# A change to a kernel

A Trainium2 kernel in raw Bass. Each change is traced through the code before it is run; then its result is given, and at the end why.

## The inputs

The reference program's inputs, by name, type and shape:

~~~text
x: float32 [2, 64, 64, 256]
L0_conv_Wq: float32 [256, 256]
L0_conv_Wk: float32 [256, 256]
L0_conv_Wv1: float32 [256, 256]
L0_conv_Wv2: float32 [256, 256]
L0_conv_Wo: float32 [256, 256]
L0_conv_ln_agg_g: float32 [256]
L0_conv_ln_agg_b: float32 [256]
L0_conv_W1: float32 [256, 512]
L0_conv_b1: float32 [512]
L0_conv_W2: float32 [512, 256]
L0_conv_b2: float32 [256]
L0_conv_ln_out_g: float32 [256]
L0_conv_ln_out_b: float32 [256]
L1_conv_mh_in_w: float32 [1160, 256]
L1_conv_mh_conv_w: float32 [640, 1, 4]
L1_conv_mh_conv_b: float32 [640]
L1_conv_mh_dt_bias: float32 [8]
L1_conv_mh_A_log: float32 [8]
L1_conv_mh_D: float32 [8]
L1_conv_mh_norm_w: float32 [512]
L1_conv_mh_out_w: float32 [256, 512]
L1_conv_mv_in_w: float32 [1160, 256]
L1_conv_mv_conv_w: float32 [640, 1, 4]
L1_conv_mv_conv_b: float32 [640]
L1_conv_mv_dt_bias: float32 [8]
L1_conv_mv_A_log: float32 [8]
L1_conv_mv_D: float32 [8]
L1_conv_mv_norm_w: float32 [512]
L1_conv_mv_out_w: float32 [256, 512]
L1_conv_fc_w: float32 [256, 1024]
L1_conv_fc_b: float32 [256]
~~~

## The kernel

This version passes the check below. Parts that the changes do not touch are left out, as marked.

~~~python
from contextlib import ExitStack
import concourse.bass as bass
from concourse import mybir
F32 = mybir.dt.float32
F32R = mybir.dt.float32r
ALU = mybir.AluOpType
ACT = mybir.ActivationFunctionType
AX_X = mybir.AxisListType.X
P = 128
BANK = 512
B, N, E = 2, 64, 256
H = 8
DK = E // H
PAIRS = H // 2
TOK = B * N * N
KT = E // P
# ... lines 17 to 20 left out
SPLIT = (("hi", "hi"), ("lo", "hi"), ("hi", "lo"))
# ... lines 22 to 32 left out
L = 64
CHUNK = 512
TT = CHUNK // P
SEQS = CHUNK // L
NCHUNK = TOK // CHUNK
A_LOG_MAX = 80.0
def need(eng, sem, value):
    if isinstance(value, int) and value <= 0:
        return
    eng.wait_ge(sem, value)
def need_apart(eng, passed, *waits):
    for sem, value in waits:
        need(eng, sem, value)
    eng.sem_inc(passed, 1)
class Tools:
    def __init__(self, nc, ctx, tag):
        self.nc, self.ctx, self.tag = nc, ctx, tag
    def sb(self, name, shape, dt=F32):
        return self.ctx.enter_context(self.nc.sbuf_tensor(f"{self.tag}_{name}", shape, dt))
    def banks(self, n=8):
        return [self.ctx.enter_context(self.nc.psum_tensor(f"{self.tag}_bank{i}", [P, BANK], F32)) for i in range(n)]
    def sem(self, name):
        return self.nc.alloc_semaphore(name=f"{self.tag}_{name}")
class Chain:
    def __init__(self, eng, sem, base=0):
        self.eng, self.sem, self.base, self.n = eng, sem, base, 0
    def mark(self, ins):
        self.n += 1
        ins.then_inc(self.sem, 1)
    def value(self):
        return self.base + self.n
    def wait(self):
        self.eng.wait_ge(self.sem, self.value())
    def link(self, ins):
        self.mark(ins)
        self.wait()
def make_identity(pool, ident, sem):
    pool.memset(ident[:, :], 0.0).then_inc(sem, 1)
# ... lines 71 to 218 stand in the diff
    DD = 22
    M = 32
    LB = 4
    NG = N // LB
    KL = 8
    JB = 4
# ... lines 225 to 230 stand in the diff
        bank = t_.banks(NB)
        X_ = [ctx.enter_context(nc.psum_tensor(f"att_x{u}", [P, BANK], F32)) for u in range(2)]
# ... lines 233 to 253 stand in the diff
        o_copied, o_stored = sem("o_copied"), [sem(f"o_stored{u}") for u in range(2)]
# ... lines 255 to 266 stand in the diff
        NORM_AT = {m + 1: k for m, k in INVERT_AT.items()}
        TURN_AT = {m + 1 + h: 2 * k + h for m, k in NORM_AT.items() for h in range(2)}
# ... lines 269 to 274 stand in the diff
                    sp.dma_start(q[b * 64:(b + 1) * 64, :],
                                 qk_dram[n * 64:(n + 1) * 64, b * N * N:(b + 1) * N * N]).then_inc(q_loaded, 16)
            def load_k(n, c):
                need(sp, scored, n * NG + (c - 1) * (KL // LB))
                for b in range(B):
                    for h2 in range(2):
# ... lines 281 to 287 stand in the diff
                    sp.dma_start(v2in[h2 * N:(h2 + 1) * N, :, :], v2_dram[c // 2, c % 2, h2]).then_inc(v2_loaded, 16)
            def load_v1(c, half):
                for h2 in range(2):
                    sp.dma_start(v1[half][h2 * N:(h2 + 1) * N, :, :],
                                 v1_dram[c // 2, c % 2, h2][:, half * (N // 2):(half + 1) * (N // 2)])\
                        .then_inc(v1_loaded[half], 16)
            def store(c, e):
                pr, b = c // 2, c % 2
                sp.wait_ge(o_copied, c * N + (e + 1) * EB)
                rows = out_dram[pr * 2 * DK:(pr + 1) * 2 * DK, b * N * N + e * EB * N:b * N * N + (e + 1) * EB * N]
# ... lines 298 to 327 stand in the diff
                        load_k(n + 1, 1)
            for u in range(2):
# ... lines 330 to 339 stand in the diff
                              v2.unsqueeze(1).broadcast_to((P, 2, d1 - d0, N)), ALU.mult).then_inc(ready, 1)
        @block.gpsimd
        def _(pool):
            for u in range(2):
                pool.memset(kb[u][:, :, :, :], 0.0).then_inc(kb_zeroed, 1)
            make_identity(pool, ident, ident_set)
            for u in range(2):
                pool.memset(w[u][:, :, :, :], 0.0).then_inc(w_zeroed, 1)
            def norm(n, k):
                pool.wait_ge(inverted, n * NK + k + 1)
# ... lines 350 to 357 stand in the diff
                if n < PAIRS and m in NORM_AT:
                    norm(n, NORM_AT[m])
        @block.vector
        def _(dve):
            def least_of(n, k):
                if k == 0:
                    dve.wait_ge(s_copied, (n + 1) * NG)
# ... lines 365 to 384 stand in the diff
                if n < PAIRS and m in LEAST_AT:
                    least_of(n, LEAST_AT[m])
                if n < PAIRS and m in INVERT_AT:
                    invert(n, INVERT_AT[m])
        @block.tensor
        def _(pe):
            pe.wait_ge(ident_set, 2)
            qv = q[:, :].rearrange("p (i l) -> p l i", l=N)
            def scores(n, g):
                c = g * LB // KL
                if g == 0:
# ... lines 396 to 416 stand in the diff
                mm.then_inc(turned, 1)
            def row(c, i):
                r = c * N + i
                if i % WB == 0:
                    pe.wait_ge(w_built, (c * 8 + i // WB + 1) * 2)
                need(pe, o_copied, r - NB + 1)
                for s in range(STRIPS):
                    if i % 2 == 0 and s == 0:
                        pe.wait_ge(av_by_dve, r // 2 + 1)
                    if i % 2 == 0 and s == DD // STRIP_D:
                        pe.wait_ge(av_by_pool, r // 2 + 1)
# ... lines 428 to 439 stand in the diff
                    scores(n, m)
                if n < PAIRS and m in TURN_AT:
                    turn(n, TURN_AT[m])
        @block.scalar
        def _(act):
            act.wait_ge(w_zeroed, 2)
            def copy_scores(n, g):
                if g == 0:
                    need(act, turned, n * (N // JB))
                act.wait_ge(scored, n * NG + g + 1)
                act.activation(raw[:, :, :, g * LB:(g + 1) * LB].rearrange("p j h l -> p l h j"),
                               X_[g % 2][:, :].rearrange("p (l h j) -> p l h j", l=LB, h=2), ACT.Copy, scale=-SCALE)\
                    .then_inc(s_copied, 1)
            def exps(n, j0, j1):
                for j in range(j0, j1):
# ... lines 455 to 477 stand in the diff
                if k % 4 == 0:
                    act.wait_ge(v1_loaded[half], c * 32 + 32)
                need(act, i_done, (c * 8 + k - 1) * WB)
                for h2 in range(2):
                    r = slice(h2 * N, (h2 + 1) * N)
                    act.activation(w[k % 2][r, :, :, h2 * 16:h2 * 16 + STRIP_D],
                                   v1[half][r, (k % 4) * WB:(k % 4 + 1) * WB, :]
                                   .rearrange("p i (s d) -> p i s d", s=STRIPS), ACT.Copy).then_inc(w_built, 1)
            def evict(c, i):
                e = i // EB
                if i % EB == 0:
                    need(act, o_stored[e % 2], (c * (N // EB // 2) + e // 2) * 16 * STRIP_D)
                act.wait_ge(i_done, c * N + i + 1)
                act.activation(ev[e % 2][:, i % EB, :], bank[(c * N + i) % NB][:, :], ACT.Copy).then_inc(o_copied, 1)
                if i % WB == 1 and i // WB < 7:
# ... lines 493 to 507 stand in the diff
                    copy_scores(n, m)
                if n < PAIRS and m in TURN_AT:
                    copy_att(n, TURN_AT[m])
                if n < PAIRS:
                    exps(n, *EXPS[m])
class Carried:
    def __init__(self, nc, ctx):
        t_ = Tools(nc, ctx, "dt")
# ... lines 516 to 518 left out
        self.raw = [t_.sb(f"raw{d}", [P, n, NH]) for d in range(2)]
        self.dt = [t_.sb(f"dt{d}", [P, n, NH]) for d in range(2)]
        self.step = {s: t_.sb("dt_" + s, [P, n, NH]) for s in ("x", "e", "u", "d", "lnu", "r")}
# ... lines 522 to 524 left out
def block_mlp(nc, x, attn_dram, W, x1, mamba, carried):
    with ExitStack() as ctx:
        t_ = Tools(nc, ctx, "mlp")
        sb, sem = t_.sb, t_.sem
        bank = t_.banks()
# ... lines 530 to 532 left out
        ident = sb("ident", [P, P])
# ... lines 534 to 537 left out
        att = [sb(f"att{u}", [P, KT, CHUNK]) for u in range(2)]
        xin = [sb(f"xin{u}", [P, TT, E]) for u in range(2)]
# ... lines 540 to 551 left out
        raw, dt, step_, dtb, nega = carried.raw, carried.dt, carried.step, carried.dtb, carried.nega
        ident_set, w_loaded, eps_set = sem("ident_set"), sem("w_loaded"), sem("eps_set")
# ... lines 554 to 575 left out
        block = ctx.enter_context(nc.Block())
        @block.sync
        def _(sp):
            def load(c, u):
                if c >= NCHUNK:
                    return
                need(sp, added, 2 * c - 2)
                sp.dma_start(att[u][:, :, :], attv[:, :, c * CHUNK:(c + 1) * CHUNK]).then_inc(in_loaded[u], 16)
                sp.dma_start(xin[u][:, :, :], rows_in[c]).then_inc(in_loaded[u], 16)
            def store(c, u):
                sp.wait_ge(o_ready, c + 1)
                sp.dma_start(rows_out[c], o[u][:, :, :]).then_inc(o_stored[u], 16)
# ... lines 588 to 591 left out
            sp.dma_start(wo[:, :, :], W["Wo"].rearrange("(k p) n -> p k n", p=P)).then_inc(wo_loaded, 16)
            load(0, 0)
            for n, name in (("g1", "ln_agg_g"), ("be1", "ln_agg_b"), ("b2", "b2"), ("g2", "ln_out_g"),
                            ("be2", "ln_out_b")):
                sp.dma_start(row[n][:, :], W[name].partition_broadcast(P)).then_inc(rows_loaded, 16)
            sp.dma_start(b1[:, :], W["b1"]).then_inc(rows_loaded, 16)
            load(1, 1)
            sp.dma_start(w1[:, :, :], W["W1"].rearrange("(k p) n -> p k n", p=P)).then_inc(w_loaded, 16)
# ... lines 600 to 616 left out
        def _(pool):
            pool.memset(eps[:, :], EPS).then_inc(eps_set, 1)
            make_identity(pool, ident, ident_set)
            pool.memset(wdt[:, :, :], 0.0).then_inc(wdt_zeroed, 1)
            for d in range(2):
                pool.wait_ge(win_loaded, 16 * d + 16)
                for k in range(KT):
                    pool.tensor_copy(carried.win_hi[d][:, k], win[:, k]).then_inc(win_split, 1)
                pool.wait_ge(win_split, 2 * KT * d + KT)
                for k in range(KT):
                    pool.tensor_tensor(carried.win_lo[d][:, k], win[:, k], carried.win_hi[d][:, k], ALU.subtract)\
                        .then_inc(win_split, 1)
                pool.wait_ge(win_split, 2 * KT * d + 2 * KT)
        @block.tensor
        def _(pe):
# ... lines 632 to 717 left out
        def _(act):
# ... lines 719 to 787 left out
        def _(dve):
# ... lines 789 to 791 left out
            def layer_norm(n, c, chain, v, out, gain, bias, done):
                for t in range(TT):
                    ins = dve.bn_stats(stats[n][:, t, :], v[:, t, :])
# ... lines 795 to 873 left out
def block_mamba(nc, W2, x1, out, prev, carried, dt_dram):
    with ExitStack() as ctx:
        t_ = Tools(nc, ctx, "mb")
        sb, sem = t_.sb, t_.sem
        bank = t_.banks()
        PR_ = bank[0:3]
# ... lines 880 to 887 left out
        ident = sb("ident", [P, P])
# ... lines 889 to 892 left out
        raw, dtt, step_of_dt, dtb, nega = carried.raw, carried.dt, carried.step, carried.dtb, carried.nega
# ... lines 894 to 896 left out
        bias = sb("bias", [P, E])
        xin = [sb(f"xin{u}", [P, TT, E]) for u in range(2)]
        pv = [sb(f"pv{u}", [P, TT, E]) for u in range(2)]
        ot = [sb(f"ot{u}", [P, TT, E]) for u in range(2)]
        xT_hi, xT_lo = sb("xT_hi", [P, KT, CHUNK], F32R), sb("xT_lo", [P, KT, CHUNK], F32R)
# ... lines 902 to 929 left out
        turned, xT_copied, x_split, proj_done = sem("turned"), sem("xT_copied"), sem("x_split"), sem("proj_done")
# ... lines 931 to 939 left out
        PARTS = [(0, HN, NT, -1), (1, 0, NT, 6)]
        GROUPS = [("x", CT, XB0 + CT * P, 0)]
        for m in range(CT):
            GROUPS += [("x", m, XB0 + m * P, (m + 1) % 2), ("z", m, m * P, 2)]
        NG = len(GROUPS)
# ... lines 945 to 954 left out
        rows = {n: a.rearrange("(c t p) e -> c p t e", t=TT, p=P) for n, a in (("x", x1), ("o", prev))}
        grid = {n: a.rearrange("(b h c t q) e -> b q h c t e", b=B, h=N, t=2, q=2)
                for n, a in (("x", x1), ("o", out), ("p", prev), ("d", dt_dram[2]))}
        block = ctx.enter_context(nc.Block())
# ... lines 959 to 1115 left out
            def turn_x(c):
                pe.wait_ge(x_silued, CT * c + CT)
                for p in range(PAIR):
                    if p == 0:
                        pe.wait_ge(conv_done, GR * c + 4)
                    elif p == 1:
                        pe.wait_ge(z_silued, CT * c + CT)
                        for n, (_, _, _, first) in enumerate(PARTS):
                            if c == first + 7:
                                pe.wait_ge(dAT_ready, n + 1)
                    elif p == 2:
                        pe.wait_ge(conv_done, GR * c + GR)
                    else:
                        pe.wait_ge(xtok_copied, PAIR * c + 1)
                    for m in range(CT):
                        mm = pe.transpose(PR_[XTOK_BANK[p]][:, m * P:(m + 1) * P], xc[c % 2][:, m, p * P:(p + 1) * P],
                                          ident[:, :])
                    mm.then_inc(xtok_done, 1)
# ... lines 1134 to 1213 left out
        def _(act):
# ... lines 1215 to 1253 left out
            def exp_negative(n):
                _, n0, n1, _ = PARTS[n]
# ... lines 1256 to 1258 left out
            def log_and_inverse(n):
                _, n0, n1, _ = PARTS[n]
# ... lines 1261 to 1265 left out
            def decay_of(n):
                _, n0, n1, _ = PARTS[n]
                act.wait_ge(prod_ready, n + 1)
                act.activation(step_of_dt["u"][:, n0:n1, :], step_of_dt["u"][:, n0:n1, :], ACT.Exp).then_inc(dA_ready, 1)
            def copy_dAT(n, b):
                _, n0, n1, _ = PARTS[n]
# ... lines 1272 to 1316 left out
        def _(dve):
# ... lines 1318 to 1329 left out
            def parts_of(n):
                d, n0, n1, _ = PARTS[n]
# ... lines 1332 to 1369 left out
            def tap(c, j, back):
# ... lines 1371 to 1376 left out
                src = PR_[j % 2][:, :].rearrange("p (s t) -> p s t", s=SEQS)[:, :, 0:L - back]
# ... lines 1378 to 1394 left out
            def add_skip(c, half):
# ... lines 1396 to 1398 left out
                for q in range(2):
                    dve.wait_ge(y_done, 4 * c + 2 * half + q + 1)
                    for hp in range(2):
                        m = 2 * half + hp
                        pq = "p (a q t) -> p q a t"
                        ins = dve.scalar_tensor_tensor(
# ... lines 1405 to 1408 left out
                    ins.then_inc(y_read, 1)
# ... lines 1410 to 1414 left out
            def mean_square(c):
                dve.wait_ge(col_done, c + 1)
                dve.tensor_scalar(ms[:, :], PR_[1][:, 0:TT], 1.0 / DI, EPS, ALU.mult, ALU.add).then_inc(col_read, 1)
            def scale_out(c, t):
# ... lines 1419 to 1425 left out
                dve.scalar_tensor_tensor(out=ot[c % 2][:, t, :], in0=YA_[t // 2][:, (t % 2) * E:(t % 2 + 1) * E],
                                         scalar=rstd[:, t:t + 1], in1=pv[c % 2][:, t, :] if way(c) else bias[:, :],
                                         op0=ALU.mult, op1=ALU.add).then_inc(out_read, 1)
# ... lines 1429 to 1488 left out
def build(nc, T, out):
    def scratch(name, shape):
        return nc.dram_tensor(name, shape, F32, kind="Internal").ap()
    qk = scratch("qk_t", (2 * E, TOK))
    v = scratch("v", (TOK, 2 * E))
    mixed = scratch("mixed_t", (E, TOK))
# ... lines 1495 to 1502 stand in the diff
    dt_dram = [scratch(n, shape) for n, shape in (("dA_rows", (TOK * NH,)), ("dA_cols", (TOK * NH,)),
                                                  ("dt_raw", (TOK, NH)))]
    with ExitStack() as ctx:
        carried = Carried(nc, ctx)
        with nc.cleanup_on_exit():
            block_mlp(nc, T["x"], mixed, T, x1, W2, carried)
        block_mamba(nc, W2, x1, out, by_rows, carried, dt_dram)
def kernel(**inputs):
# ... lines 1511 to 1534 left out
    T = {n: nc.dram_tensor("in_" + n, v.shape, mybir.dt.from_np(v.dtype), kind="ExternalInput").ap()
# ... lines 1536 to 1540 left out
~~~

## The check

Each version is built for the chip and then run in the instruction-level simulator with its race detector on. The run must end, and the outputs must be finite and agree with the reference within bounds. A version can fail by a data race, a semaphore race, a deadlock, NaN or inf, wrong values, a read of memory that it has not written, or a refusal by the build. The simulator fills memory that was never written with NaN and refuses most reads of bytes that still belong to an earlier tile.

## Change 1, to the kernel above

~~~diff
--- before.py
+++ after.py
@@ -71,148 +71,7 @@
     pool.wait_ge(sem, 1)
     pool.affine_select(out=ident[:, :], in_=ident[:, :], compare_op=ALU.not_equal, fill=1.0, base=0,
                        pattern=[[-1, P]], channel_multiplier=1).then_inc(sem, 1)
-def block_projections(nc, x, W, qk_dram, v_dram):
-    STEPS = TOK // CHUNK
-    with ExitStack() as ctx:
-        t_ = Tools(nc, ctx, "prj")
-        sb, sem = t_.sb, t_.sem
-        bank = t_.banks()
-        T_, Q_, V_ = bank[0:2], bank[2:6], bank[6:8]
-        ident = sb("ident", [P, P])
-        wqk = sb("wqk", [P, 2, KT, E])
-        wv = sb("wv", [P, KT, 2, E])
-        wqk_ = {n: sb(f"wqk_{n}", [P, 2, KT, E], F32R) for n in ("hi", "lo")}
-        wv_ = {n: sb(f"wv_{n}", [P, KT, 2 * E], F32R) for n in ("hi", "lo")}
-        xin = [sb(f"xin{u}", [P, TT, E]) for u in range(2)]
-        xT = {n: [sb(f"xT{u}_{n}", [P, KT, CHUNK], F32R) for u in range(2)] for n in ("hi", "lo")}
-        w_split = sem("w_split")
-        qk = [sb(f"qk{u}", [P, 4, CHUNK]) for u in range(2)]
-        vs = [sb(f"vs{u}", [P, TT, 2 * E]) for u in range(2)]
-        ident_set, qk_w_loaded, v_w_loaded = sem("ident_set"), sem("qk_w_loaded"), sem("v_w_loaded")
-        x_loaded = [sem(f"x_loaded{u}") for u in range(2)]
-        transposed, xT_hi_ready, xT_lo_ready = sem("transposed"), sem("xT_hi_ready"), sem("xT_lo_ready")
-        qk_done, qk_by_act, qk_by_dve = sem("qk_done"), sem("qk_by_act"), sem("qk_by_dve")
-        v_done, v_by_act, v_by_dve = sem("v_done"), sem("v_by_act"), sem("v_by_dve")
-        qk_stored = [sem(f"qk_stored{u}") for u in range(2)]
-        v_stored = [sem(f"v_stored{u}") for u in range(2)]
-        block = ctx.enter_context(nc.Block())
-        rows = x.rearrange("(g t p) c -> g p t c", t=TT, p=P)
-        qk_out = qk_dram.rearrange("(m p) t -> p m t", p=P)
-        v_out = v_dram.rearrange("(g t p) c -> g p t c", t=TT, p=P)
-        def stages(eng, step):
-            step(0, 0, False)
-            step(1, 1, False)
-            with eng.Fori(1, STEPS // 2 - 1) as r:
-                step(r * 2, 0, False)
-                step(r * 2 + 1, 1, False)
-            step(STEPS - 2, 0, False)
-            step(STEPS - 1, 1, True)
-        @block.sync
-        def _(sp):
-            def load(t, u):
-                need(sp, transposed, 2 * t - 2)
-                sp.dma_start(xin[u][:, :, :], rows[t]).then_inc(x_loaded[u], 16)
-            load(0, 0)
-            for m, name in enumerate(("Wq", "Wk")):
-                sp.dma_start(wqk[:, m], W[name].rearrange("(k p) n -> p k n", p=P)).then_inc(qk_w_loaded, 16)
-            load(1, 1)
-            for m, name in enumerate(("Wv1", "Wv2")):
-                sp.dma_start(wv[:, :, m], W[name].rearrange("(k p) n -> p k n", p=P)).then_inc(v_w_loaded, 16)
-            with sp.Fori(1, STEPS // 2) as r:
-                load(r * 2, 0)
-                load(r * 2 + 1, 1)
-        @block.gpsimd
-        def _(pool):
-            make_identity(pool, ident, ident_set)
-            def store(t, u, last):
-                pool.wait_ge(qk_by_act, 2 * t + 2)
-                pool.wait_ge(qk_by_dve, 2 * t + 2)
-                pool.dma_start(qk_out[:, :, bass.ds(t * CHUNK, CHUNK)], qk[u][:, :, :]).then_inc(qk_stored[u], 16)
-                pool.wait_ge(v_by_act, 2 * t + 2)
-                pool.wait_ge(v_by_dve, 2 * t + 2)
-                pool.dma_start(v_out[t], vs[u][:, :, :]).then_inc(v_stored[u], 16)
-            stages(pool, store)
-            for u in range(2):
-                pool.wait_ge(qk_stored[u], 16 * STEPS // 2)
-                pool.wait_ge(v_stored[u], 16 * STEPS // 2)
-        TERMS = [(k, xn, wn) for k in range(KT) for xn, wn in SPLIT]
-        @block.tensor
-        def _(pe):
-            def turn(t, u):
-                pe.wait_ge(x_loaded[u], (t // 2) * 16 + 16)
-                need(pe, xT_lo_ready, 2 * t)
-                for k in range(KT):
-                    for tile in range(TT):
-                        mm = pe.transpose(T_[k][:, tile * P:(tile + 1) * P], xin[u][:, tile, k * P:(k + 1) * P],
-                                          ident[:, :])
-                    mm.then_inc(transposed, 1)
-            def step(t, u, last):
-                pe.wait_ge(xT_lo_ready, 2 * t + 2)
-                need(pe, qk_by_act, 2 * t)
-                need(pe, qk_by_dve, 2 * t)
-                for m in range(4):
-                    for i, (k, xn, wn) in enumerate(TERMS):
-                        mm = pe.matmul(Q_[m][:, :], wqk_[wn][:, m // 2, k, (m % 2) * P:(m % 2 + 1) * P],
-                                       xT[xn][u][:, k, :], start=(i == 0), stop=(i == len(TERMS) - 1))
-                    mm.then_inc(qk_done, 1)
-                if not last:
-                    turn(t + 1, 1 - u)
-                if isinstance(t, int) and t == 0:
-                    pe.wait_ge(w_split, 4)
-                for tile in range(TT):
-                    need(pe, (v_by_act, v_by_dve)[tile % 2], 2 * t + tile // 2)
-                    for i, (k, xn, wn) in enumerate(TERMS):
-                        mm = pe.matmul(V_[tile % 2][:, :], xT[xn][u][:, k, tile * P:(tile + 1) * P],
-                                       wv_[wn][:, k, :], start=(i == 0), stop=(i == len(TERMS) - 1))
-                    mm.then_inc(v_done, 1)
-            pe.wait_ge(ident_set, 2)
-            turn(0, 0)
-            pe.wait_ge(w_split, 2)
-            stages(pe, step)
-        def evacuate(eng, copy, mine):
-            by_qk, by_v = ((qk_by_act, v_by_act), (qk_by_dve, v_by_dve))[mine]
-            def copy_xT(t, u):
-                need(eng, v_done, TT * (t - 1))
-                for k in range(KT):
-                    if mine == 0:
-                        eng.wait_ge(transposed, 2 * t + k + 1)
-                        copy(xT["hi"][u][:, k, :], T_[k][:, :]).then_inc(xT_hi_ready, 1)
-                    else:
-                        eng.wait_ge(xT_hi_ready, 2 * t + k + 1)
-                        eng.tensor_tensor(xT["lo"][u][:, k, :], T_[k][:, :], xT["hi"][u][:, k, :], ALU.subtract)\
-                            .then_inc(xT_lo_ready, 1)
-            def step(t, u, last):
-                need(eng, qk_stored[u], (t // 2) * 16)
-                for m in (2 * mine, 2 * mine + 1):
-                    eng.wait_ge(qk_done, 4 * t + m + 1)
-                    copy(qk[u][:, m, :], Q_[m][:, :]).then_inc(by_qk, 1)
-                if not last:
-                    copy_xT(t + 1, 1 - u)
-                need(eng, v_stored[u], (t // 2) * 16)
-                for tile in (mine, mine + 2):
-                    eng.wait_ge(v_done, TT * t + tile + 1)
-                    copy(vs[u][:, tile, :], V_[mine][:, :]).then_inc(by_v, 1)
-            if mine == 1:
-                for n, (src, loaded, parts) in enumerate(((wqk[:, :, :, :], qk_w_loaded, wqk_),
-                                                          (wv[:, :, :, :].rearrange("p k v n -> p k (v n)"),
-                                                           v_w_loaded, wv_))):
-                    hi, lo = (parts[h][:] for h in ("hi", "lo"))
-                    eng.wait_ge(loaded, 32)
-                    copy(hi, src).then_inc(w_split, 1)
-                    eng.wait_ge(w_split, 2 * n + 1)
-                    eng.tensor_tensor(lo, src, hi, ALU.subtract).then_inc(w_split, 1)
-                    if n == 0:
-                        copy_xT(0, 0)
-            else:
-                copy_xT(0, 0)
-            stages(eng, step)
-        @block.scalar
-        def _(act):
-            evacuate(act, lambda o, i: act.activation(o, i, ACT.Copy), 0)
-        @block.vector
-        def _(dve):
-            evacuate(dve, lambda o, i: dve.tensor_copy(o, i), 1)
-def block_attention(nc, qk_dram, v_dram, out_dram):
+def block_attention(nc, x, W, qk_dram, v_dram, out_dram):
     NB = 3
     WB = 8
     EB = 4
@@ -225,6 +84,10 @@
     JK = 8
     NK = N // JK
     STEPS = N
+    XN = TOK // CHUNK
+    SUMS_BY_ACT = 5
+    FRESH = 2
+    TERMS = [(k, xn, wn) for k in range(KT) for xn, wn in SPLIT]
     with ExitStack() as ctx:
         t_ = Tools(nc, ctx, "att")
         sb, sem = t_.sb, t_.sem
@@ -233,21 +96,43 @@
         v2ps = ctx.enter_context(nc.psum_tensor("att_v2ps", [P, 3 * BANK], F32))
         ident = sb("ident", [P, P])
         q = sb("q", [P, N * N])
-        kb = [sb(f"kb{u}", [P, KL, 2, N]) for u in range(2)]
+        kb = [sb(f"kb{u}", [P, 2, KL, N]) for u in range(2)]
         raw = sb("raw", [P, N, 2, N])
         least, rsum, rinv = sb("least", [P, N, 2]), sb("rsum", [P, N, 2]), sb("rinv", [P, N, 2])
-        att = [sb(f"att{u}", [P, B * N, N]) for u in range(2)]
+        early = ExitStack()
+        with early:
+            e_ = Tools(nc, early, "att")
+            wqk = e_.sb("wqk", [P, 2, KT, E])
+            wqk_ = {n: e_.sb(f"wqk_{n}", [P, 2, KT, E], F32R) for n in ("hi", "lo")}
+            qk = [e_.sb(f"qk{u}", [P, 4, CHUNK]) for u in range(2)]
+        att = [sb("att0", [P, B * N, N])]
+        early = ExitStack()
+        with early:
+            e_ = Tools(nc, early, "att")
+            vs = [e_.sb(f"vs{u}", [P, TT, 2 * E]) for u in range(2)]
+            xin = [e_.sb(f"xin{u}", [P, TT, E]) for u in range(2)]
+            wv = e_.sb("wv", [P, KT, 2, E])
+            wv_ = {n: e_.sb(f"wv_{n}", [P, KT, 2 * E], F32R) for n in ("hi", "lo")}
+            xT = {n: [e_.sb(f"xT{u}_{n}", [P, KT, CHUNK], F32R) for u in range(2)] for n in ("hi", "lo")}
+        att.append(sb("att1", [P, B * N, N]))
+        av = [sb(f"av{u}", [P, 2, DK, N]) for u in range(2)]
+        ev = [sb(f"ev{u}", [P, EB, BANK]) for u in range(2)]
         v1, v2in = [sb(f"v1_{u}", [P, N // 2, DK]) for u in range(2)], sb("v2in", [P, N, DK])
         v2sb = sb("v2sb", [P, DK - DD, N])
-        av = [sb(f"av{u}", [P, 2, DK, N]) for u in range(2)]
         w = [sb(f"w{u}", [P, WB, STRIPS, M]) for u in range(2)]
-        ev = [sb(f"ev{u}", [P, EB, BANK]) for u in range(2)]
         ident_set, kb_zeroed, q_loaded = sem("ident_set"), sem("kb_zeroed"), sem("q_loaded")
         k_loaded = [sem(f"k_loaded{u}") for u in range(2)]
         v1_loaded, v2_loaded = [sem(f"v1_loaded{u}") for u in range(2)], sem("v2_loaded")
         scored, s_copied, least_found = sem("scored"), sem("s_copied"), sem("least_found")
+        summed = sem("summed")
         exped, inverted, normed = sem("exped"), sem("inverted"), sem("normed")
-        turned, t_copied = sem("turned"), sem("t_copied")
+        turned, t_copied, t_by_dve = sem("turned"), sem("t_copied"), sem("t_by_dve")
+        qk_w_loaded, v_w_loaded, w_split = sem("qk_w_loaded"), sem("v_w_loaded"), sem("w_split")
+        x_loaded = [sem(f"x_loaded{u}") for u in range(2)]
+        transposed, xT_hi_ready, xT_lo_ready = sem("transposed"), sem("xT_hi_ready"), sem("xT_lo_ready")
+        qk_done, v_done = sem("qk_done"), sem("v_done")
+        qk_by, v_by = [[sem(f"{n}_by_{e}") for e in ("act", "dve")] for n in ("qk", "v")]
+        qk_stored, v_stored = [[sem(f"{n}_stored{u}") for u in range(2)] for n in ("qk", "v")]
         v2_in_sb, v2_in_ps = sem("v2_in_sb"), sem("v2_in_ps")
         w_zeroed, w_built = sem("w_zeroed"), sem("w_built")
         av_by_dve, av_by_pool, i_done = sem("av_by_dve"), sem("av_by_pool"), sem("i_done")
@@ -255,12 +140,22 @@
         v1_dram = v_dram.rearrange("(b i l) (v r h d) -> v r b h l i d", b=B, i=N, v=2, r=PAIRS, h=2)[0]
         v2_dram = v_dram.rearrange("(b l j) (v r h d) -> v r b h l j d", b=B, l=N, v=2, r=PAIRS, h=2)[1]
         v2d = v2ps[:, 0:DD * N].rearrange("p (d j) -> p d j", d=DD)
+        v2raw = v2in[:, :, :].rearrange("p j d -> p d j")
+        part = [v2ps[:, u * BANK:(u + 1) * BANK] for u in range(3)]
+        T_ = [[X_[0][:, :], X_[1][:, :]], part[1:3]]
+        Q_ = [b[:, :] for b in bank] + part
+        x_rows = x.rearrange("(g t p) c -> g p t c", t=TT, p=P)
+        qk_out = qk_dram.rearrange("(m p) t -> p m t", p=P)
+        v_out = v_dram.rearrange("(g t p) c -> g p t c", t=TT, p=P)
+        def att_copied(n):
+            return 8 + n * (N // JB)
+        SCORES_AT = {v: range(4 * (v - 2), 4 * (v - 1)) for v in range(2, 6)}
+        EXPS_BESIDE = {v: v - 6 for v in range(6, 14)}
+        SUM_BESIDE = {v: v - 7 for v in range(7, 15)}
+        TURN_BESIDE = {v: v - 8 for v in range(8, 16)}
         NC = PAIRS * B
-        FIRST_EXP = 18
-        def exps_until(m):
-            k = m - FIRST_EXP + 1
-            return max(0, min(N, 2 * k if k <= 12 else 24 + 3 * (k - 12) // 2))
-        EXPS = [(exps_until(m - 1), exps_until(m)) for m in range(STEPS)]
+        PER_STEP = [0] * 18 + [2] * 12 + [1, 0, 1] + [2, 2, 1] * 8
+        EXPS = [(min(N, sum(PER_STEP[:m])), min(N, sum(PER_STEP[:m + 1]))) for m in range(STEPS)]
         exp_step = [next(m for m in range(STEPS) if EXPS[m][1] > j) for j in range(N)]
         LEAST_AT = {exp_step[k * JK] - 1: k for k in range(NK)}
         INVERT_AT = {exp_step[k * JK + JK - 1] + 2: k for k in range(NK)}
@@ -269,6 +164,10 @@
         block = ctx.enter_context(nc.Block())
         @block.sync
         def _(sp):
+            def load_x(u):
+                if u < 2 * XN:
+                    need(sp, transposed, 2 * u - 2)
+                    sp.dma_start(xin[u % 2][:, :, :], x_rows[u % XN]).then_inc(x_loaded[u % 2], 16)
             def load_q(n):
                 need(sp, scored, n * NG)
                 for b in range(B):
@@ -281,7 +180,7 @@
                         lo = (2 * b + h2) * DK
                         src = qk_dram[E + n * 64 + h2 * DK:E + n * 64 + (h2 + 1) * DK,
                                       b * N * N + c * KL * N:b * N * N + (c + 1) * KL * N]
-                        sp.dma_start(kb[c % 2][lo:lo + DK, :, h2, :], src.rearrange("p (l j) -> p l j", l=KL))\
+                        sp.dma_start(kb[c % 2][lo:lo + DK, h2, :, :], src.rearrange("p (l j) -> p l j", l=KL))\
                             .then_inc(k_loaded[c % 2], 16)
             def load_v2(c):
                 for h2 in range(2):
@@ -298,30 +197,60 @@
                 for d8 in range(STRIP_D):
                     sp.dma_start(rows.rearrange("(x d) (i j) -> d x i j", d=STRIP_D, i=EB)[d8],
                                  ev[e % 2][d8:P:16, :, d8 * N:(d8 + 1) * N]).then_inc(o_stored[e % 2], 16)
+            load_x(0)
+            for m, name in enumerate(("Wq", "Wk")):
+                sp.dma_start(wqk[:, m], W[name].rearrange("(k p) n -> p k n", p=P)).then_inc(qk_w_loaded, 16)
+            load_x(1)
+            for m, name in enumerate(("Wv1", "Wv2")):
+                sp.dma_start(wv[:, :, m], W[name].rearrange("(k p) n -> p k n", p=P)).then_inc(v_w_loaded, 16)
+            for u in range(2, XN + 2):
+                load_x(u)
             sp.wait_ge(kb_zeroed, 2)
+            for u in range(2):
+                sp.wait_ge(qk_stored[u], XN // 2 * 16)
             load_q(0)
             load_k(0, 0)
             load_k(0, 1)
+            load_x(XN + 2)
+            load_x(XN + 3)
+            load_k(0, 2)
+            load_x(XN + 4)
+            load_k(0, 3)
+            load_k(0, 4)
+            load_x(XN + 5)
+            load_k(0, 5)
+            load_k(0, 6)
+            load_x(XN + 6)
+            load_k(0, 7)
+            load_x(XN + 7)
+            load_q(1)
+            load_k(1, 0)
+            load_k(1, 1)
+            for v in range(8, 11):
+                load_x(XN + v)
+            for u in range(2):
+                sp.wait_ge(v_stored[u], XN // 4 * 16)
             load_v2(0)
             for half in range(2):
                 load_v1(0, half)
-            for k in range(2, N // KL):
-                load_k(0, k)
-            load_q(1)
-            load_k(1, 0)
-            load_k(1, 1)
+            for v in range(11, XN):
+                load_x(XN + v)
+            for u in range(2):
+                sp.wait_ge(v_stored[u], XN // 2 * 16)
             for c in range(NC):
                 n = c // 2 + 1
                 if c + 1 < NC:
                     sp.wait_ge(v2_in_ps, c + 1)
+                    sp.wait_ge(av_by_dve, c * (N // 2) + FRESH)
+                    sp.wait_ge(av_by_pool, c * (N // 2) + FRESH)
                     load_v2(c + 1)
                 for e in range(N // EB):
+                    if c % 2 == 0 and n < PAIRS and e < N // KL - 2:
+                        load_k(n, e + 2)
                     store(c, e)
                     if c + 1 < NC and e in (7, 14):
                         sp.wait_ge(w_built, (c * 8 + (4 if e == 7 else 8)) * 2)
                         load_v1(c + 1, 0 if e == 7 else 1)
-                    if c % 2 == 0 and n < PAIRS and e < N // KL - 2:
-                        load_k(n, e + 2)
                     if c % 2 == 0 and n + 1 < PAIRS and e == 9:
                         load_q(n + 1)
                         load_k(n + 1, 0)
@@ -330,10 +259,17 @@
                 sp.wait_ge(o_stored[u], 16 * STRIP_D * (B * PAIRS * N // EB // 2))
         def product(eng, t, v2_ready, ready, v2, d0, d1):
             pr, c, m = t // STEPS, t // (N // 2), t % (N // 2)
+            if t == 0:
+                eng.wait_ge(t_by_dve, N // JB // 2)
+                eng.wait_ge(v_done, XN * TT)
             if t % STEPS == 0:
-                eng.wait_ge(t_copied, (pr + 1) * (N // JB))
+                eng.wait_ge(t_copied, att_copied(pr))
             if m == 0:
+                eng.wait_ge(v2_loaded, c * 32 + 32)
+            if m == FRESH:
                 eng.wait_ge(v2_ready, c + 1)
+            if m < FRESH:
+                v2 = v2raw[:, d0:d1]
             need(eng, i_done, 2 * t - 2)
             a = att[pr % 2][:, t % STEPS * 2:t % STEPS * 2 + 2, :]
             eng.tensor_tensor(av[t % 2][:, :, d0:d1, :], a.unsqueeze(2).broadcast_to((P, 2, d1 - d0, N)),
@@ -350,8 +286,16 @@
                 v = raw[:, k * JK:(k + 1) * JK, :, :]
                 pool.tensor_tensor(v, v, rinv[:, k * JK:(k + 1) * JK, :].unsqueeze(3).broadcast_to((P, JK, 2, N)),
                                    ALU.mult).then_inc(normed, 1)
-            for k in range(NK):
-                norm(0, k)
+            for t in range(XN):
+                for e in range(2):
+                    pool.wait_ge(qk_by[e], 2 * t + 2)
+                pool.dma_start(qk_out[:, :, t * CHUNK:(t + 1) * CHUNK], qk[t % 2][:, :, :]).then_inc(qk_stored[t % 2], 16)
+            for v in range(XN):
+                if v in SUM_BESIDE:
+                    norm(0, SUM_BESIDE[v])
+                for e in range(2):
+                    pool.wait_ge(v_by[e], 2 * v + 2)
+                pool.dma_start(v_out[v], vs[v % 2][:, :, :]).then_inc(v_stored[v % 2], 16)
             for t in range(PAIRS * STEPS):
                 n, m = t // STEPS + 1, t % STEPS
                 product(pool, t, v2_in_sb, av_by_pool, v2sb[:, :, :], DD, DK)
@@ -365,20 +309,61 @@
                 dve.tensor_reduce(least[:, k * JK:(k + 1) * JK, :], raw[:, k * JK:(k + 1) * JK, :, :], AX_X, ALU.min)\
                     .then_inc(least_found, 1)
             def invert(n, k):
+                js = slice(k * JK, (k + 1) * JK)
                 dve.wait_ge(exped, n * NK + k + 1)
-                dve.reciprocal(rinv[:, k * JK:(k + 1) * JK, :], rsum[:, k * JK:(k + 1) * JK, :]).then_inc(inverted, 1)
+                if n == 0 or k >= SUMS_BY_ACT:
+                    dve.tensor_reduce(rsum[:, js, :], raw[:, js, :, :], AX_X, ALU.add).then_inc(summed, 1)
+                    dve.wait_ge(summed, k + 1 if n == 0 else NK + (n - 1) * (NK - SUMS_BY_ACT) + k - SUMS_BY_ACT + 1)
+                dve.reciprocal(rinv[:, js, :], rsum[:, js, :]).then_inc(inverted, 1)
             def copy_att(n, g):
                 dve.wait_ge(turned, n * (N // JB) + g + 1)
                 dve.tensor_copy(att[n % 2][:, :, g * JB:(g + 1) * JB].rearrange("p m j -> p j m"),
-                                X_[g % 2][:, :].rearrange("p (j m) -> p j m", j=JB)).then_inc(t_copied, 1)
-            for k in range(NK):
-                least_of(0, k)
-            invert(0, 0)
-            for k in range(NK):
-                if k + 1 < NK:
-                    invert(0, k + 1)
-                copy_att(0, 2 * k)
-                copy_att(0, 2 * k + 1)
+                                X_[g % 2][:, :].rearrange("p (j m) -> p j m", j=JB)).then_inc(t_by_dve, 1)
+            def split_w(n):
+                src, loaded, parts = ((wqk[:, :, :, :], qk_w_loaded, wqk_),
+                                      (wv[:, :, :, :].rearrange("p k v n -> p k (v n)"), v_w_loaded, wv_))[n]
+                hi, lo = (parts[h][:] for h in ("hi", "lo"))
+                dve.wait_ge(loaded, 32)
+                dve.tensor_copy(hi, src).then_inc(w_split, 1)
+                dve.wait_ge(w_split, 2 * n + 1)
+                dve.tensor_tensor(lo, src, hi, ALU.subtract).then_inc(w_split, 1)
+            def xT_lo(u):
+                if u < 2 * XN:
+                    for k in range(KT):
+                        dve.wait_ge(xT_hi_ready, 2 * u + k + 1)
+                        dve.tensor_tensor(xT["lo"][u % 2][:, k, :], T_[u // XN][k], xT["hi"][u % 2][:, k, :],
+                                          ALU.subtract).then_inc(xT_lo_ready, 1)
+            def evict_qk(t, m):
+                if m == 1:
+                    need(dve, qk_stored[t % 2], t // 2 * 16)
+                dve.wait_ge(qk_done, 4 * t + m + 1)
+                dve.tensor_copy(qk[t % 2][:, m, :], Q_[(4 * t + m) % 6]).then_inc(qk_by[1], 1)
+            def evict_v(v, tile):
+                if tile == 1:
+                    need(dve, v_stored[v % 2], v // 2 * 16)
+                dve.wait_ge(v_done, TT * v + tile + 1)
+                dve.tensor_copy(vs[v % 2][:, tile, :], bank[(TT * v + tile) % NB][:, :]).then_inc(v_by[1], 1)
+            split_w(0)
+            xT_lo(0)
+            for t in range(XN):
+                evict_qk(t, 1)
+                xT_lo(t + 1)
+                evict_qk(t, 3)
+                if t == 1:
+                    split_w(1)
+            for v in range(XN):
+                evict_v(v, 1)
+                xT_lo(XN + v + 1)
+                evict_v(v, 3)
+                if v == 5:
+                    least_of(0, 0)
+                    least_of(0, 1)
+                if v in EXPS_BESIDE and EXPS_BESIDE[v] + 2 < NK:
+                    least_of(0, EXPS_BESIDE[v] + 2)
+                if v in TURN_BESIDE:
+                    copy_att(0, 2 * TURN_BESIDE[v] + 1)
+                if v in SUM_BESIDE:
+                    invert(0, SUM_BESIDE[v])
             for t in range(PAIRS * STEPS):
                 n, m = t // STEPS + 1, t % STEPS
                 product(dve, t, v2_in_ps, av_by_dve, v2d, 0, DD)
@@ -396,21 +381,23 @@
                     pe.wait_ge(q_loaded, n * 32 + 32)
                 if g * LB % KL == 0:
                     pe.wait_ge(k_loaded[c % 2], (n * (N // KL // 2) + c // 2) * 64 + 64)
-                if g < 2:
-                    need(pe, t_copied, n * (N // JB) + g - 1)
+                if g < 2 and n == 0:
+                    pe.wait_ge(xT_lo_ready, 2 * XN)
+                elif g < 2:
+                    pe.wait_ge(t_copied, att_copied(n - 1) + g - 1)
                 else:
                     pe.wait_ge(s_copied, n * NG + g - 1)
                 for l4 in range(LB):
                     for b in range(B):
                         r = slice(b * 64, (b + 1) * 64)
                         mm = pe.matmul(X_[g % 2][r, l4 * P:(l4 + 1) * P], qv[r, g * LB + l4, :],
-                                       kb[c % 2][r, (g * LB + l4) % KL, :, :], start=True, stop=True)
+                                       kb[c % 2][r, :, (g * LB + l4) % KL, :], start=True, stop=True)
                 mm.then_inc(scored, 1)
             def turn(n, g):
                 if g % 2 == 0:
                     pe.wait_ge(normed, n * NK + g // 2 + 1)
                 if g >= 2:
-                    pe.wait_ge(t_copied, n * (N // JB) + g - 1)
+                    pe.wait_ge(*((t_copied, t_by_dve)[g % 2], g // 2) if n == 0 else (t_copied, att_copied(n - 1) + g - 1))
                 for j in range(JB):
                     mm = pe.transpose(X_[g % 2][:, j * P:(j + 1) * P],
                                       raw[:, g * JB + j].rearrange("p h l -> p (h l)"), ident[:, :])
@@ -428,12 +415,65 @@
                     mm = pe.matmul(bank[r % NB][s * M:(s + 1) * M, :], w[i // WB % 2][:, i % WB, s, :],
                                    av[r // 2 % 2][:, i % 2, s * STRIP_D:(s + 1) * STRIP_D, :], start=True, stop=True)
                 mm.then_inc(i_done, 1)
-            for g in range(NG):
-                scores(0, g)
-            for g in range(N // JB):
-                turn(0, g)
+            def turn_x(u):
+                if u < 2 * XN:
+                    pe.wait_ge(x_loaded[u % 2], u // 2 * 16 + 16)
+                    if u == XN:
+                        for e in range(2):
+                            pe.wait_ge(qk_by[e], 2 * XN - 2)
+                    else:
+                        need(pe, xT_lo_ready, 2 * u)
+                    for k in range(KT):
+                        for tile in range(TT):
+                            mm = pe.transpose(T_[u // XN][k][:, tile * P:(tile + 1) * P],
+                                              xin[u % 2][:, tile, k * P:(k + 1) * P], ident[:, :])
+                        mm.then_inc(transposed, 1)
+            def project_qk(t, m):
+                r = 4 * t + m - 6
+                if m == 0:
+                    pe.wait_ge(xT_lo_ready, 2 * t + 2)
+                if r >= 0:
+                    pe.wait_ge(qk_by[r % 2], r // 2 + 1)
+                for i, (k, xn, wn) in enumerate(TERMS):
+                    mm = pe.matmul(Q_[(4 * t + m) % 6], wqk_[wn][:, m // 2, k, (m % 2) * P:(m % 2 + 1) * P],
+                                   xT[xn][t % 2][:, k, :], start=(i == 0), stop=(i == len(TERMS) - 1))
+                mm.then_inc(qk_done, 1)
+            def project_v(v, tile):
+                r = TT * v + tile - NB
+                if tile == 0:
+                    pe.wait_ge(xT_lo_ready, 2 * (XN + v) + 2)
+                if v == 0:
+                    pe.wait_ge(w_split, 4)
+                    for e in range(2):
+                        pe.wait_ge(qk_by[e], 2 * XN)
+                if r >= 0:
+                    pe.wait_ge(v_by[r % 2], r // 2 + 1)
+                for i, (k, xn, wn) in enumerate(TERMS):
+                    mm = pe.matmul(bank[(TT * v + tile) % NB][:, :], xT[xn][v % 2][:, k, tile * P:(tile + 1) * P],
+                                   wv_[wn][:, k, :], start=(i == 0), stop=(i == len(TERMS) - 1))
+                mm.then_inc(v_done, 1)
+            turn_x(0)
+            pe.wait_ge(w_split, 2)
+            for t in range(XN):
+                project_qk(t, 0)
+                project_qk(t, 1)
+                turn_x(t + 1)
+                project_qk(t, 2)
+                project_qk(t, 3)
+            for v in range(XN):
+                for tile in range(TT):
+                    project_v(v, tile)
+                    if v in SCORES_AT:
+                        scores(0, SCORES_AT[v][tile])
+                    if v in TURN_BESIDE and tile < 2:
+                        turn(0, 2 * TURN_BESIDE[v] + tile)
+                    if tile == 1:
+                        turn_x(XN + v + 1)
             for t in range(PAIRS * STEPS):
                 n, m = t // STEPS + 1, t % STEPS
+                if t == 0:
+                    for e in range(2):
+                        pe.wait_ge(v_by[e], 2 * XN)
                 for i in (0, 1):
                     row(t // (N // 2), t % (N // 2) * 2 + i)
                 if n < PAIRS and m < NG:
@@ -455,23 +495,31 @@
                     if j % JK == 0:
                         act.wait_ge(least_found, n * NK + j // JK + 1)
                     for h in range(2):
-                        ins = act.activation(raw[:, j, h, :], raw[:, j, h, :], ACT.Exp, scale=-1.0,
-                                             bias=least[:, j, h:h + 1], accum_out=rsum[:, j, h:h + 1])
+                        a = raw[:, j, h, :]
+                        if n == 0 or j >= SUMS_BY_ACT * JK:
+                            ins = act.activation(a, a, ACT.Exp, scale=-1.0, bias=least[:, j, h:h + 1])
+                        else:
+                            ins = act.activation(a, a, ACT.Exp, scale=-1.0, bias=least[:, j, h:h + 1],
+                                                 accum_out=rsum[:, j, h:h + 1])
                     if j % JK == JK - 1:
                         ins.then_inc(exped, 1)
             def copy_att(n, g):
                 act.wait_ge(turned, n * (N // JB) + g + 1)
+                if n == 1 and g == 0:
+                    for u in range(2):
+                        act.wait_ge(v_stored[u], XN // 2 * 16)
                 act.activation(att[n % 2][:, :, g * JB:(g + 1) * JB].rearrange("p m j -> p j m"),
                                X_[g % 2][:, :].rearrange("p (j m) -> p j m", j=JB), ACT.Copy).then_inc(t_copied, 1)
             def turn_v2(c):
                 act.wait_ge(v2_loaded, c * 32 + 32)
                 need(act, av_by_pool, c * (N // 2))
-                v = v2in[:, :, :].rearrange("p j d -> p d j")
-                act.activation(v2sb[:, :, :], v[:, DD:], ACT.Copy).then_inc(v2_in_sb, 1)
+                if c == 0:
+                    act.wait_ge(xT_lo_ready, 4 * XN)
+                act.activation(v2sb[:, :, :], v2raw[:, DD:], ACT.Copy).then_inc(v2_in_sb, 1)
                 need(act, av_by_dve, c * (N // 2))
                 for lo in range(0, DD, BANK // N):
                     hi = min(lo + BANK // N, DD)
-                    ins = act.activation(v2d[:, lo:hi], v[:, lo:hi], ACT.Copy)
+                    ins = act.activation(v2d[:, lo:hi], v2raw[:, lo:hi], ACT.Copy)
                 ins.then_inc(v2_in_ps, 1)
             def build(c, k):
                 half = k // 4
@@ -493,15 +541,53 @@
                     build(c, i // WB + 1)
                 if c + 1 < NC and i == N - 7:
                     build(c + 1, 0)
-                if c + 1 < NC and i == N - 3:
-                    turn_v2(c + 1)
-            for g in range(NG):
-                copy_scores(0, g)
-            exps(0, 0, N)
+            def xT_hi(u):
+                if u < 2 * XN:
+                    if 2 <= u < XN + 2:
+                        act.wait_ge(qk_done, 4 * (u - 1))
+                    elif u >= XN + 2:
+                        act.wait_ge(v_done, TT * (u - XN - 1))
+                    for k in range(KT):
+                        act.wait_ge(transposed, 2 * u + k + 1)
+                        act.activation(xT["hi"][u % 2][:, k, :], T_[u // XN][k], ACT.Copy).then_inc(xT_hi_ready, 1)
+            def evict_qk(t, m):
+                if m == 0:
+                    need(act, qk_stored[t % 2], t // 2 * 16)
+                act.wait_ge(qk_done, 4 * t + m + 1)
+                act.activation(qk[t % 2][:, m, :], Q_[(4 * t + m) % 6], ACT.Copy).then_inc(qk_by[0], 1)
+            def evict_v(v, tile):
+                if tile == 0:
+                    need(act, v_stored[v % 2], v // 2 * 16)
+                act.wait_ge(v_done, TT * v + tile + 1)
+                act.activation(vs[v % 2][:, tile, :], bank[(TT * v + tile) % NB][:, :], ACT.Copy).then_inc(v_by[0], 1)
+            xT_hi(0)
+            for t in range(XN):
+                evict_qk(t, 0)
+                xT_hi(t + 1)
+                evict_qk(t, 2)
+            for v in range(XN):
+                evict_v(v, 0)
+                if v in SCORES_AT:
+                    for g in SCORES_AT[v][:2]:
+                        copy_scores(0, g)
+                if v in TURN_BESIDE:
+                    copy_att(0, 2 * TURN_BESIDE[v])
+                xT_hi(XN + v + 1)
+                if v in EXPS_BESIDE:
+                    exps(0, EXPS_BESIDE[v] * JK, EXPS_BESIDE[v] * JK + JK // 2)
+                evict_v(v, 2)
+                if v in SCORES_AT:
+                    for g in SCORES_AT[v][2:]:
+                        copy_scores(0, g)
+                if v in EXPS_BESIDE:
+                    exps(0, EXPS_BESIDE[v] * JK + JK // 2, EXPS_BESIDE[v] * JK + JK)
+            build(0, 0)
             turn_v2(0)
-            build(0, 0)
             for t in range(PAIRS * STEPS):
                 n, m = t // STEPS + 1, t % STEPS
+                c = t // (N // 2)
+                if c + 1 < NC and t % (N // 2) == N // 2 - 1:
+                    turn_v2(c + 1)
                 for i in (0, 1):
                     evict(t // (N // 2), t % (N // 2) * 2 + i)
                 if n < PAIRS and m < NG:
@@ -1495,8 +1581,7 @@
     x1 = scratch("x1", (TOK, E))
     by_rows = scratch("by_rows", (TOK, E))
     with nc.cleanup_on_exit():
-        block_projections(nc, T["x"], T, qk, v)
-        block_attention(nc, qk, v, mixed)
+        block_attention(nc, T["x"], T, qk, v, mixed)
     W = {d: {n[3:]: a for n, a in T.items() if n.startswith(d + "_")} for d in ("mh", "mv")}
     W["mh"]["fc_b"] = T["fc_b"]
     W2 = (W["mh"], W["mv"])
~~~

### Trace

1. Hunks in order.
- `block_projections` goes, with its own banks, semaphores and dynamic loops.
- `block_attention` gains `x, W`, `XN`=8192/512=16, `SUMS_BY_ACT`=5, `FRESH`=2 and `TERMS`.
- `kb` becomes `[P, 2, KL, N]`. Two `early` stacks place wqk/qk under `att0`, and vs/xin/wv/xT under `att1` and `av`.
- `T_` and `Q_` alias `X_` and `v2ps`. New semaphores: `summed`, `t_by_dve` and the projection set. `PER_STEP` replaces `exps_until`.
- sync: `load_x` is woven among the k loads; `load_k` precedes `store`.
- `product` reads `v2raw` for m<2. Pool stores qk and v. DVE gains split, low half, evictions and row sums.
- PE gains `turn_x`, `project_qk`, `project_v`; ACT gains `xT_hi`, evictions and an earlier `turn_v2`. `build` makes one call.

2. Space. Bytes per partition: ident 512, q 16384, kb 8192, raw 32768, small 1536, att 65536, av 32768, ev 16384, v1 8192, v2in 8192, v2sb 2560, w 8192 (4 strips). The sum is 201216, under about 212,800. PSUM is 3+2+3 = 8 banks.

3. Overlays. The first early group is 4096+8192+16384=28672, inside att0's 32768. The second is 16384+8192+4096+8192+16384=53248: att1 covers vs, xin, wv and half of wv_; av covers the rest of wv_ and xT. Could att0 be written before qk is stored? `copy_att(0,0)` follows turned, normed, inverted, exped, scored, then q_loaded, and sync issues `load_q(0)` only after `sp.wait_ge(qk_stored[u], XN // 2 * 16)`, both at 128. For att1, `if n == 1 and g == 0` waits for both v_stored at 128. For av, DVE and Pool both run `eng.wait_ge(v_done, XN * TT)` = 64, after which nothing reads xT or wv_.

4. Projection banks. Items 4t+m rotate over six banks; `pe.wait_ge(qk_by[r % 2], r // 2 + 1)` with r six back matches ACT taking even items and DVE odd. `turn_x(16)` writes part[1], part[2], that is Q_[4], Q_[5]. Their last items are 58 and 59, and `2 * XN - 2`=30 per engine covers items 0..59. Items 62 and 63 fall on bank[2] and part[0], so there is no collision. `project_v(0,0)` waits for all qk evictions before reusing bank[0..2].

5. xT slots. `xT_hi(u)` waits qk_done 4(u-1): u=2 gives 4, u=17 gives 64, so the u-2 readers are finished. At u=18 it waits v_done 4, which is v=0 reading u=16. DVE's low half follows hi_ready, and the next `turn_x` waits xT_lo_ready 2u, so T_ is free. ACT and DVE never read one T_ bank together, since the low half waits on that bank's hi increment.

6. First scores reuse X_, which was T_[0]. `pe.wait_ge(xT_lo_ready, 2 * XN)`=32 closes that. `turn_v2(0)` writes v2ps after `4 * XN`=64, the last reads of part[1..2]; part[0]'s last read, item 63, is earlier on DVE.

7. Does sync deadlock the woven order? `load_k(0,2)` needs scored 2, produced at v=2 tile 1, which needs x 18; x 18 and 19 are issued first. `load_k(0,4)` needs 6 (v=3); x 20, wanted by `turn_x(20)` at v=3, precedes it. `load_k(0,6)` needs 10 (v=4); x 21 precedes it. `load_q(1)` needs 16 (end of v=5); x 22 and 23 precede it. The wait v_stored ≥ 64 needs only v=0..7, with x loaded through 26. Can later stores fake that 64? Evictions for v=8 and 9 wait on the same 64 first, so they cannot. Stores 0..7 are tokens 0..4095, exactly batch 0, which c=0 loads.

8. First-pair softmax. copy_scores fills v=2..5; `least_of(0,0)` at v=5 waits s_copied 16, reached at ACT's end of v=5. Exps k at v=k+6, sum k at v=k+7, norm k in Pool at v=k+7, turn at v=k+8. Pool's norm before `store(v)` waits for DVE's end of v, which of Pool's work needs v_stored of v-2 and, from v=8, through `turned`, the norm of v-1. The cycle does not form. PE's score g waits for copy g-2, which ACT issues before the point where PE needs it.

9. Copy counts for n=0: ACT copies even groups (8), DVE odd (8). `(t_copied, t_by_dve)[g % 2], g // 2`: g=2 wants ACT 1, g=15 wants DVE 7; both are group g-2. Then n=1: `att_copied(0)+g-1` is 7 for g=0, yet X_[0]'s last reader is ACT's eighth copy. Is that a race? `row(0,0)` came earlier on PE and waited av_by_dve 1, whose product waited t_copied 8 and t_by_dve 8. Both X_ banks are therefore free. For n=2 the counts 23 and 24 name groups 14 and 15 exactly.

10. v2. `product` at m=0 waits v2_loaded and reads SBUF v2in, legal on Pool too; at m=2 it waits v2_ready. The refill of v2in waits v2_in_ps c+1 and both av counts at 32c+2, so the two raw-reading products have finished. `turn_v2(c+1)` at t=32c+31 waits for 32(c+1) products; product t needs i_done 2t-2=64c+60, and ACT has evicted through row 61, so this advances.

11. Row sums. For n≥1 and j≥40, accum is dropped and DVE reduces k=5..7. The summed target 8+3(n-1)+k-4 gives 9 at n=1,k=5 and 12 at n=2,k=5, matching. rsum and rinv reuse follows `need(act, turned, n * (N // JB))`. PER_STEP totals 66, capped at 64; the last exp falls at m=55, invert 57, norm 58, turns 59 and 60, inside 64.

12. `load_k` before `store`: at e it needs scored through t=2e+1, hence row 4e+3 and o_copied 4e+1, meaning row 4e, which needs store e-2, already issued. kb slices `kb[c % 2][r, :, idx, :]` keep (h, j) column order; loads write `h2` first on the same partitions, and the memset zeroes the rest.

13. Operand rules. `xT_lo` and `product` have at most one PSUM input each. The strided `v2raw` broadcast has three free dims, as `a` already does. The reductions are fp32. The Trainium skill's PSUM page allows VectorE at most one tensor input from PSUM, which holds here.

14. Nothing found stands. The riskiest new access is av and att1 over the projection buffers, closed by `eng.wait_ge(v_done, XN * TT)` and the v_stored wait; the tightest count is scores(1,0), closed through row 0. The printed lines point to a clean run, with residual risk in the hidden lines and the density of waits.

Verdict before the run: it passes the check (chance of passing: 84 in 100).

### Result

The version passed the check. It also gave the right result on a Trainium2 chip.

## Why change 1 passed

A near version read memory that it had not written, or went out of bounds:

~~~text
RuntimeError: Attempt to read data for sbuf tensor att_vs1 (id: 30) accessed memory that's potentially conflicting with
  - att_av0 (line 51, 
~~~

From that version to this one:

~~~diff
--- before.py
+++ after.py
@@ -110,9 +110,9 @@
         with early:
             e_ = Tools(nc, early, "att")
+            vs = [e_.sb(f"vs{u}", [P, TT, 2 * E]) for u in range(2)]
+            xin = [e_.sb(f"xin{u}", [P, TT, E]) for u in range(2)]
             wv = e_.sb("wv", [P, KT, 2, E])
             wv_ = {n: e_.sb(f"wv_{n}", [P, KT, 2 * E], F32R) for n in ("hi", "lo")}
-            xin = [e_.sb(f"xin{u}", [P, TT, E]) for u in range(2)]
             xT = {n: [e_.sb(f"xT{u}_{n}", [P, KT, CHUNK], F32R) for u in range(2)] for n in ("hi", "lo")}
-            vs = [e_.sb(f"vs{u}", [P, TT, 2 * E]) for u in range(2)]
         att.append(sb("att1", [P, B * N, N]))
         av = [sb(f"av{u}", [P, 2, DK, N]) for u in range(2)]
@@ -262,4 +262,5 @@
             if t == 0:
                 eng.wait_ge(t_by_dve, N // JB // 2)
+                eng.wait_ge(v_done, XN * TT)
             if t % STEPS == 0:
                 eng.wait_ge(t_copied, att_copied(pr))
@@ -505,4 +506,7 @@
             def copy_att(n, g):
                 act.wait_ge(turned, n * (N // JB) + g + 1)
+                if n == 1 and g == 0:
+                    for u in range(2):
+                        act.wait_ge(v_stored[u], XN // 2 * 16)
                 act.activation(att[n % 2][:, :, g * JB:(g + 1) * JB].rearrange("p m j -> p j m"),
                                X_[g % 2][:, :].rearrange("p (j m) -> p j m", j=JB), ACT.Copy).then_inc(t_copied, 1)
~~~

The easiest place to break was the reuse of SBUF by the second `early` group. Offsets there, in bytes per partition: `att1` takes 0 to 32768, `av0` to 49152, `av1` to 65536.

In the near version `vs` came last, after 4096+8192+8192+16384 = 36864 bytes, so `vs1` lay at 45056 to 53248 and shared 4096 bytes with `av0`. The first products write `av0`. They waited on `t_by_dve`, `t_copied` and `v2_loaded`; the last follows only the first four stores of each buffer, and none of them follows the final stores. The message names a read of `att_vs1` against `att_av0`; the reader is likely the last `pool.dma_start(v_out[v], ...)`.

Now `vs` lies at 0 to 16384, under `att1`, whose first writer is `copy_att(1, 0)` on ACT. It first runs `act.wait_ge(v_stored[u], XN // 2 * 16)`, which is 128, or all eight stores per buffer. The Trainium skill's DMA page says that only the full increment means the data has landed.

`av` now covers `wv_lo` and `xT`, whose last readers are matmuls; `eng.wait_ge(v_done, XN * TT)`, 64, closes them. That wait alone would not have saved the near version, because `v_done` precedes eviction and store.

The trace in hindsight. Step 1 is wrong in one detail: ACT's `turn_v2` is not earlier. `turn_v2(c + 1)` ran inside `evict` right after row 61 and now runs at the start of the next step, after that step's copies and exps, and `turn_v2(0)` now follows `build(0, 0)`; step 10 uses the right place. Step 3 decided it: it placed each early buffer under its successor and matched the two new waits to the last readers, 64 matmul groups for `xT` and `wv_`, 128 for each `v_stored`. Its offsets recount exactly. Steps 4 to 6 and 9 to 11 also recount, among them items 58 and 59 on `Q_[4]` and `Q_[5]`, and the `PER_STEP` total of 66.

Step 2's four strips rest on a left-out definition of `STRIPS`. The pass settles the trace's residual doubt about hidden lines for this check, and the chip run gave the right result.

To carry over. When a change lays new buffers over freed SBUF, compute the byte offsets and, for every overlapping pair, find the wait, direct or through a chain of waits, or the explicit drain or barrier, that puts the first write by each engine that writes the new buffer after completion of the old one's last reader (or writer) on each engine. Where that reader is a DMA store, a wait on the store's own full semaphore count closes it.
